# Deformable-convolution layer, additive attention and top-8 expert routing over images

A Trainium2 kernel in raw Bass, and a series of changes to it. Each change is traced through the code, then its result is given.

`program` runs three parts in turn: `first_layer_and_attention`, `route_and_experts` and `combine`, which hand tokens, logits and expert outputs to each other through internal DRAM tensors. In the first part every engine but GpSimd walks its own fixed list of steps, computed by `list_schedule` and `order_of`, and semaphores counted through `Line` order the steps across engines and across neighbouring images. For the deformable convolution, the Vector engine copies four-corner patches from `side_ps` into the two slots of `patch`, and the sync queue stores them in `patches_d`. GpSimd then gathers, for each subblock, 18 runs of 128 elements per partition into one of five slots of `gathered`. The `sample` step multiplies these by `corner_w` and sums nine taps and four corners per channel into `y`, which feeds the chain of mixing, norms, MLP and attention.

## The inputs

The reference program's inputs, by name, type and shape:

~~~text
x: float32 [8, 56, 56, 128]
L0_conv_w_in: float32 [128, 128]
L0_conv_b_in: float32 [128]
L0_conv_dw_w: float32 [128, 1, 3, 3]
L0_conv_dw_b: float32 [128]
L0_conv_bn_g: float32 [128]
L0_conv_bn_b: float32 [128]
L0_conv_bn_m: float32 [128]
L0_conv_bn_v: float32 [128]
L0_conv_w_off: float32 [128, 72]
L0_conv_b_off: float32 [72]
L0_conv_w_msk: float32 [128, 36]
L0_conv_b_msk: float32 [36]
L0_conv_w_out: float32 [128, 128]
L0_conv_b_out: float32 [128]
L0_conv_ln1_g: float32 [128]
L0_conv_ln1_b: float32 [128]
L0_conv_w_fc1: float32 [128, 512]
L0_conv_b_fc1: float32 [512]
L0_conv_w_fc2: float32 [512, 128]
L0_conv_b_fc2: float32 [128]
L0_conv_ln2_g: float32 [128]
L0_conv_ln2_b: float32 [128]
L0_conv_gamma1: float32 [128]
L0_conv_gamma2: float32 [128]
L1_attn_W1: float32 [256, 16]
L1_attn_b1: float32 [16]
L1_attn_w2: float32 [16, 1]
L1_attn_b2: float32 [1]
L1_ffn_gate_w: float32 [64, 128]
L1_ffn_gate_b: float32 [64]
L1_ffn_weight1: float32 [64, 129, 512]
L1_ffn_weight2: float32 [64, 513, 128]
~~~

## The kernel

This version passes the check below. Parts that the changes do not touch are left out, as marked.

~~~python
import concourse.bass as bass
from concourse import mybir
from contextlib import ExitStack
F32 = mybir.dt.float32
I32 = mybir.dt.int32
U32 = mybir.dt.uint32
ALU = mybir.AluOpType
ACT = mybir.ActivationFunctionType
AX_X = mybir.AxisListType.X
P = 128
C = 128
H = W = 56
S = H * W
GROUPS, CG, TAPS = 4, 32, 9
HP = H + 2
PATCHES = HP * HP
NPATCH = (PATCHES + P - 1) // P
SUB = 64
NSUB = S // SUB
SAMPLES = GROUPS // 2 * TAPS
BAND_ROWS = 8
BAND = BAND_ROWS * W
NBAND = H // BAND_ROWS
BAND_SUBS = BAND // SUB
PARAMS = GROUPS // 2 * TAPS * 3
NBLK = (S + P - 1) // P
A = 16
ROWS8 = P // A
CHUNK = 1024
E = 64
K_TOP = 8
HID = 512
EPS = 1e-5
GATHER_SLOTS = 5
X1_SLOTS = 10
TANH_SLOTS = 5
FLOOR_MAGIC = 8388608.0
RSQRT_MAGIC = 1597463007.0
def blk_rows(k):
    return min(P, S - k * P)
def patch_rows(i):
    return min(P, PATCHES - i * P)
def chunks_of(k):
    tiles = k + 1
    n = -(-tiles * P // CHUNK)
    cuts = [tiles * i // n for i in range(n + 1)]
    return [list(range(cuts[i], cuts[i + 1])) for i in range(n)]
def chunk_width(tiles):
    return sum(blk_rows(j) for j in tiles)
EARLY = 5
def key_column(odd, k):
    return (EARLY * P + S) - k * P - blk_rows(k) if odd else k * P
def value_place(odd, k):
    return NBLK + EARLY - 1 - k if odd else k
def x1_place(odd, k):
    return ((NBLK if odd else 0) + k) % X1_SLOTS
def column_in_chunk(odd, tiles, j):
    return key_column(odd, j) - key_column(odd, tiles[-1] if odd else tiles[0])
CHUNK_INDEX = {}
UNIT_INDEX = {}
QUAD_INDEX = {}
# ... lines 62 to 68 left out
CHUNKS, UNITS, QUADS = len(CHUNK_INDEX), len(UNIT_INDEX), len(QUAD_INDEX)
def gather_slot(t):
    return t % GATHER_SLOTS
SLOT_USES = [sum(gather_slot(t) == b for t in range(NSUB)) for b in range(GATHER_SLOTS)]
def slot_use(t):
    return sum(gather_slot(u) == gather_slot(t) for u in range(t))
def last_user(t):
    for u in range(t - 1, t - NSUB - 1, -1):
        if gather_slot(u % NSUB) == gather_slot(t):
            return u
DUE_BLOCKS = 24.6
CHAIN_URGENT = 2
SAMPLE_URGENT = 1
READY = 1.3
SHARE = (1.75, 8, 33)
CHAIN_BEGIN = 0.8
HANDOFF = 0.1
DMA_US = 2.3
TABLE_US = 1.3
GATHER_US = 1.04
CHAIN = ("turn", "mix", "turn_mid", "hidden", "mlp_out", "turn_norm", "keys")
CHAIN_AT = (.0, .1, .27, .37, .5, .75, .85)
SIDE = ("image_in", "project_in", "patches", "conv", "offsets", "route", "logits")
SIDE_READER = {"conv": "act"}
LASTS = {
    ("pe", "image_in"): .6, ("pe", "project_in"): 1.3, ("pe", "patches"): .6, ("pe", "conv"): 11.5, ("pe", "offsets"): 2.5,
    ("pe", "turn"): .45, ("pe", "mix"): 1.5, ("pe", "turn_mid"): .45, ("pe", "hidden"): 2.1, ("pe", "mlp_out"): 1.4,
    ("pe", "turn_norm"): .45, ("pe", "keys"): 1.5, ("pe", "route"): .25, ("pe", "logits"): .3,
    ("dve", "image_in"): .7, ("dve", "project_in"): .7, ("dve", "patches"): .8, ("dve", "offsets"): 3.5, ("dve", "weights"): 2.8,
    ("dve", "sample"): 5.2, ("dve", "turn"): .4, ("dve", "mix"): 3.9, ("dve", "turn_mid"): .4, ("dve", "mlp_out"): 7.2,
    ("dve", "turn_norm"): .4, ("dve", "keys"): .6, ("dve", "mask"): .4, ("dve", "finish"): 4.5, ("dve", "route"): .4, ("dve", "logits"): .4,
    ("act", "conv"): .6, ("act", "offsets"): .3, ("act", "hidden"): .7,
}
def lasts(engine, step):
    what = step[0]
    if (engine, what) in LASTS:
        return LASTS[engine, what]
    if engine == "sp":
        return .1
    if engine == "pool":
        return SAMPLES * GATHER_US
    tiles = chunks_of(step[1])[step[2]]
    w = chunk_width(tiles)
    if what == "unit":
        return w * .00066 + .05 if engine == "pe" else w * .00079 + .19
    if what == "exp":
        return w * .00079 + .25
    q = step[3]
    turned, summed = len(tiles[4 * q:4 * q + 4]), len(tiles[4 * q - 4:4 * q]) if q else 0
    return .13 * turned + .33 * summed + .05 if engine == "pe" else .2 * turned + .2
def due_times():
# ... lines 120 to 128 left out
    for k in range(NBLK):
        due["x_in", k] = k - .02
        begin, pace = k + CHAIN_BEGIN, 1
        due["sample", 2 * k] = k - SAMPLE_URGENT
        if 2 * k + 1 < NSUB:
            due["sample", 2 * k + 1] = k + .5 - SAMPLE_URGENT
        else:
            begin, pace = k + .46, .75
# ... lines 137 to 153 left out
def needs():
    out = {}
    def at(age, engine, what, *place):
        return age, engine, (what, *place)
    def before(engine, what, i, count, ring=1):
        return at(0, engine, what, i - ring) if i >= ring else at(1, engine, what, count - 1)
# ... lines 160 to 162 left out
    for g in range(NBAND):
        used = at(1, "dve", "sample", (g + 1) * BAND_SUBS - 1)
        out["sp", ("image_in", g)] = [before("pe", "image_in", g, NBAND, 2), at(1, "dve", "sample", 2 * g)]
        out["pe", ("image_in", g)] = [at(0, "sp", "image_in", g), at(1, "pe", "conv", NBAND - 1)]
        out["dve", ("image_in", g)] = [at(0, "pe", "image_in", g)]
# ... lines 168 to 176 left out
    for t in range(NPATCH):
        band = min(NBAND - 1, ((t * P + P + HP) // HP - 1) // BAND_ROWS)
        out["pe", ("patches", t)] = [at(0, "dve", "project_in", band)]
        out["dve", ("patches", t)] = [at(0, "pe", "patches", t), before("sp", "patches", t, NPATCH, 2)]
        out["sp", ("patches", t)] = [at(0, "dve", "patches", t), at(2, "dve", "sample", NSUB - 1)]
    for t in range(NSUB):
        last = last_user(t)
# ... lines 184 to 252 left out
def list_schedule(images=6):
# ... lines 254 to 256 left out
    met = {}
    def add(n, engine, step):
        ready[engine].append((n * DUE_BLOCKS + due[step], n, step))
    for n in range(images):
# ... lines 261 to 273 left out
    while True:
# ... lines 275 to 303 left out
        for x in users.get((n, e, step), ()):
            if (x[1] == e) == (what == "free"):
                waiting[x] -= 1
                if not waiting[x]:
                    add(*x)
    if len(times) < images * len(need):
        raise ValueError("the steps wait for each other")
    m = images - 3
    start = times[m, "dve", ("sample", 0)]
    period = times[m + 1, "dve", ("sample", 0)] - start
    return {(e, s): times[m, e, s] - start for e, s in need}, period
def order_of(engine, schedule):
    times, period = schedule
    out = []
    for (e, step), t in times.items():
        if e == engine:
            age = int(t // period)
            if not -1 <= age <= 1:
                raise ValueError("a step is too far from its image")
            out.append((t - age * period, age, step))
    out.sort()
    return [(age, step) for _, age, step in out]
class Line:
    def __init__(self, sem, per_image, step=1):
        self.sem, self.per_image, self.step = sem, per_image, step
    @property
    def lead(self):
        return self.per_image * self.step
    def after(self, image, i):
        return image * self.lead + (self.lead + (i + 1) * self.step)
    def free(self, image, i, ring):
        return self.after(image, i - ring if i >= ring or self.per_image % ring == 0 else -1)
def first_layer_and_attention(nc, io, x2_d, xln2_d, logits_d, patches_d, images):
    with ExitStack() as ctx:
        def sb(name, shape, dt=F32):
            return ctx.enter_context(nc.sbuf_tensor(name, shape, dt))
        def ps(name, shape):
            return ctx.enter_context(nc.psum_tensor(name, shape, F32))
        def sem(name):
            return ctx.enter_context(nc.semaphore(name))
# ... lines 344 to 346 left out
        score_w = sb("score_w", [P, 4, 32])
        grid = sb("grid", [P, BAND_SUBS, 2 * SAMPLES])
        base_index = sb("base_index", [P, SAMPLES])
        chan = sb("chan", [P, 6])
        dw = sb("dw", [P, TAPS])
        taps = sb("taps", [P, TAPS, C])
        bn = sb("bn", [P, 2])
        w_in = sb("w_in", [C, C])
        w_par = sb("w_par", [C, 2, PARAMS])
        b_par = sb("b_par", [P, PARAMS])
        w_out = sb("w_out", [P, 2, C])
        w_fc1 = sb("w_fc1", [C, HID])
        w_fc2 = sb("w_fc2", [P, HID // P, C])
        rows = sb("rows", [1, HID + 2 * C])
        ones = sb("ones", [1, P])
        affine = sb("affine", [P, 6, C])
        w_key = sb("w_key", [C, ROWS8, A])
        w_q = sb("w_q", [C, A])
        w_query = sb("w_query", [C, ROWS8, ROWS8, A])
        tiny = sb("tiny", [P, 3])
        gate_w = sb("gate_w", [C, E])
        gate_b = sb("gate_b", [E, 1])
        x_band = sb("x_band", [112, 2, 4, C])
        x_pad = sb("x_pad", [C, HP, HP])
        xp_flat = sb("xp_flat", [C, PATCHES + HP + 2])
        patch = sb("patch", [P, 2, GROUPS, 4, CG])
        h_band = sb("h_band", [C, BAND])
        xy = sb("xy", [P, BAND_SUBS, SAMPLES, 2])
        cell = sb("cell", [P, BAND_SUBS, SAMPLES, 2])
        flat = sb("flat", [P, BAND_SUBS, SAMPLES])
        mask = sb("mask", [P, BAND_SUBS, SAMPLES])
        upper = sb("upper", [P, BAND_SUBS, SAMPLES])
        lower = sb("lower", [P, BAND_SUBS, SAMPLES])
        stat = sb("stat", [P, BAND_SUBS * 2])
        index = sb("index", [P, NBAND, BAND_SUBS * SAMPLES], I32)
        corner_w = sb("corner_w", [P, NBAND, BAND_SUBS, SAMPLES * 4])
        gathered = sb("gathered", [P, GATHER_SLOTS, SAMPLES * 4 * CG])
        y = sb("y", [P, 2, 2, 2 * CG])
        yT = sb("yT", [P, P])
        x_tok = sb("x_tok", [P, 2, C])
        mid = sb("mid", [P, C])
        midT = sb("midT", [C, P])
        hid = sb("hid", [P, HID // P, P])
        x1 = sb("x1", [P, X1_SLOTS, C])
# ... lines 391 to 412 left out
        chain_ps = ps("chain_ps", [P, 512])
        side_ps = ps("side_ps", [P, 512])
        consts_in = sem("consts_in")
        consts_ready = sem("consts_ready")
# ... lines 417 to 419 left out
        x_band_in = [Line(sem(f"x_band_in{i}"), (NBAND + 1 - i) // 2, 16) for i in range(2)]
        patches_out = [Line(sem(f"patches_out{i}"), (NPATCH + 1 - i) // 2, 16) for i in range(2)]
        x_tok_in = [Line(sem(f"x_tok_in{i}"), (NBLK + 1 - i) // 2, 16) for i in range(2)]
        block_out = [Line(sem(f"block_out{i}"), (NBLK + 1 - i) // 2, 48) for i in range(2)]
        gather_done = [sem(f"gather_done{i}") for i in range(GATHER_SLOTS)]
        def line(name, per_image):
            return Line(sem(name), per_image)
# ... lines 427 to 473 left out
            def period(n, odd, ages=(-1, 0, 1)):
                begin(n)
                for age, step in order_of(name, schedule):
                    if age in ages:
                        task(n - age, odd if age == 0 else not odd, step)
# ... lines 479 to 487 left out
        def _(sp):
# ... lines 489 to 491 left out
                         chan=chan, dw=dw, w_in=w_in, w_par=w_par, b_par=b_par, w_out=w_out, w_fc1=w_fc1,
                         w_fc2=w_fc2, rows=rows, affine=affine, w_key=w_key, w_q=w_q, tiny=tiny, gate_w=gate_w, gate_b=gate_b)
            for name in names:
                sp.dma_start(tiles[name][:], io[name]).then_inc(consts_in, 16)
            for ln in (*x_band_in, *patches_out, *x_tok_in, *block_out):
                nc.sync.sem_inc(ln.sem, ln.lead)
            def task(n, odd, name):
                what, i = name[:2]
                b = i % 2
                if what == "image_in":
                    sp.wait_ge(band_turned.sem, band_turned.free(n, i, 2))
                    sp.dma_start(x_band[:, b], io["x"][bass.ds(n * S + i * BAND, BAND), :]
                                 .rearrange("(q p) c -> p q c", p=112)).then_inc(x_band_in[b].sem, 16)
                elif what == "patches":
                    sp.wait_ge(patch_ready.sem, patch_ready.after(n, i))
                    if i < 2 and not (isinstance(n, int) and n == 0):
                        sp.wait_ge(sampled.sem, sampled.after(n - 1, -1))
                    sp.dma_start(patches_d[int(odd)][i * P:i * P + patch_rows(i), :],
                                 patch[:patch_rows(i), b].rearrange("p g k c -> p (g k c)")).then_inc(patches_out[b].sem, 16)
                elif what == "x_in":
                    sp.wait_ge(mid_ready.sem, mid_ready.free(n, i, 2))
                    sp.dma_start(x_tok[:blk_rows(i), b], io["x"][bass.ds(n * S + i * P, blk_rows(i)), :])\
                        .then_inc(x_tok_in[b].sem, 16)
                elif what == "route":
                    r = blk_rows(i)
                    sp.wait_ge(ln2_ready.sem, ln2_ready.after(n, i))
                    sp.dma_start(x2_d[bass.ds(n * S + i * P, r), :], x2[:r, b]).then_inc(block_out[b].sem, 16)
                    sp.dma_start(xln2_d[bass.ds(n * S + i * P, r), :], xln2[:r, b]).then_inc(block_out[b].sem, 16)
                elif what == "logits":
                    r = blk_rows(i)
                    sp.wait_ge(logits_copied.sem, logits_copied.after(n, i))
                    sp.dma_start(logits_d[bass.ds(n * E, E), i * P:i * P + r], logit[:, b, :r])\
                        .then_inc(block_out[b].sem, 16)
            walk(sp, "sp", task)
            for ln in block_out:
                sp.wait_ge(ln.sem, ln.after(images - 1, ln.per_image - 1))
            for ln in patches_out:
                sp.wait_ge(ln.sem, ln.after(images - 1, ln.per_image - 1))
        @block.gpsimd
        def _(pool):
            def gathers(n, odd):
                for ln in patches_out:
                    pool.wait_ge(ln.sem, ln.after(n, ln.per_image - 1))
                    nc.gpsimd.sem_inc(pool_step, 1)
                for t in range(NSUB):
                    g, tt = divmod(t, BAND_SUBS)
                    b = gather_slot(t)
                    if tt == 0:
                        pool.wait_ge(index_ready.sem, index_ready.after(n, g))
                        nc.gpsimd.sem_inc(pool_step, 1)
                    pool.wait_ge(sampled.sem, sampled.after(n, last_user(t)))
                    nc.gpsimd.sem_inc(pool_step, 1)
                    for j in range(SAMPLES):
                        at = tt * SAMPLES + j
                        pool.indirect_dma_start(
                            gathered[:, b, j * 4 * CG:(j + 1) * 4 * CG], None, patches_flat[int(odd)],
                            bass.IndirectOffsetOnAxis(ap=index[:, g, at:at + 1].bitcast(U32), axis=0),
                        ).then_inc(gather_done[b], 16)
            patches_flat = [d.rearrange("n (g k) -> (n g) k", g=GROUPS) for d in patches_d]
            gathers(0, False)
            if images > 2:
# ... lines 553 to 557 left out
        def _(dve):
            v = nc.vector
            def settle():
                return v.drain()
# ... lines 562 to 573 left out
            for t in range(TAPS):
                v.tensor_scalar(taps[:, t], ident[:], dw[:, t:t + 1], None, ALU.mult)
            for i in range(ROWS8):
                v.tensor_copy(w_query[:, i, i], w_q[:])
            v.tensor_scalar(score_w[:], score_place[:], tiny[:, 1:2], None, ALU.mult)
            v.tensor_tensor(grid[:], grid[:], b_par[:, None, 0:2 * SAMPLES].to_broadcast([P, BAND_SUBS, 2 * SAMPLES]),
                            ALU.add)
            for s in (0, 3):
                v.tensor_tensor(affine[:, s], affine[:, s], affine[:, s + 2], ALU.mult)
                v.tensor_tensor(affine[:, s + 1], affine[:, s + 1], affine[:, s + 2], ALU.mult)
            v.tensor_tensor(bn[:, 1:2], chan[:, 1:2], chan[:, 4:5], ALU.subtract)
            settle()
            def rsqrt(src, r):
                v.tensor_scalar(var[:r], src, EPS, None, ALU.add)
                v.tensor_scalar(newton[:r, 0:1], src, EPS, -0.5, ALU.add, ALU.mult)
                settle()
                v.tensor_scalar(rstd[:r].bitcast(I32), var[:r].bitcast(I32), -0.5, RSQRT_MAGIC, ALU.mult, ALU.add)
                settle()
                for _ in range(3):
                    v.tensor_scalar(newton[:r, 1:2], rstd[:r], rstd[:r], newton[:r, 0:1], ALU.mult, ALU.mult)
                    settle()
                    v.tensor_scalar(rstd[:r], newton[:r, 1:2], 1.5, rstd[:r], ALU.add, ALU.mult)
                    settle()
            def moments(src, r):
                v.bn_stats(bst[:r], src)
                settle()
                v.bn_aggr(mv[:r], bst[:r])
                settle()
                rsqrt(mv[:r, 1:2], r)
            rsqrt(chan[:, 5:6], P)
            v.tensor_tensor(bn[:, 0:1], rstd[:], chan[:, 2:3], ALU.mult)
            settle()
            v.scalar_tensor_tensor(bn[:, 1:2], bn[:, 1:2], bn[:, 0:1], chan[:, 3:4], ALU.mult, ALU.add)
            settle().then_inc(consts_ready, 1)
            def wait(ln, image, i):
                dve.wait_ge(ln.sem, ln.after(image, i))
            def add_norm(src, out, residual, s, r):
                moments(src, r)
                v.scalar_tensor_tensor(ln_a[:r], src, mv[:r, 0:1], affine[:r, s], ALU.subtract, ALU.mult)
                v.tensor_tensor(ln_b[:r], residual, affine[:r, s + 1], ALU.add)
                settle()
            def task(n, odd, name):
                what, i = name[:2]
                b = i % 2
                if what == "image_in":
                    rs = slice(1 + i * BAND_ROWS, 1 + (i + 1) * BAND_ROWS)
                    wait(band_turned, n, i)
                    wait(conv_done, n, -1)
                    v.tensor_copy(x_pad[:, rs, 1:W + 1], side_ps[:, :BAND].rearrange("p (a b) -> p a b", b=W))\
                        .then_inc(band_copied.sem, 1)
                    settle().then_inc(side_read, 1)
                elif what == "project_in":
                    rs = slice(1 + i * BAND_ROWS, 1 + (i + 1) * BAND_ROWS)
                    wait(in_projected, n, i)
                    wait(patch_turned, n, -1)
                    v.tensor_scalar(xp_flat[:, :PATCHES].rearrange("p (a b) -> p a b", b=HP)[:, rs, 1:W + 1], side_ps[:, :BAND].rearrange("p (a b) -> p a b", b=W),
                                    chan[:, 0:1], None, ALU.add)\
                        .then_inc(in_copied.sem, 1)
                    settle().then_inc(side_read, 1)
                elif what == "patches":
                    wait(patch_turned, n, i)
                    dve.wait_ge(patches_out[b].sem, patches_out[b].after(n, i // 2 - 1))
                    v.tensor_copy(patch[:patch_rows(i), b].rearrange("p g k c -> p k g c"),
                                  side_ps[:patch_rows(i)].rearrange("p (k g c) -> p k g c", k=4, g=GROUPS))\
                        .then_inc(patch_ready.sem, 1)
                    settle().then_inc(side_read, 1)
                elif what == "offsets":
                    wait(params_done, n, i)
                    par = side_ps[:, :BAND_SUBS * PARAMS].rearrange("p (t c) -> p t c", c=PARAMS)
                    xyf = xy[:].rearrange("p t s a -> p t (s a)")
                    v.tensor_tensor(xyf, par[:, :, :2 * SAMPLES], grid[:], ALU.add)
                    v.tensor_tensor(mask[:], par[:, :, 2 * SAMPLES:],
                                    b_par[:, None, 2 * SAMPLES:].to_broadcast([P, BAND_SUBS, SAMPLES]), ALU.add)
                    settle().then_inc(side_read, 1)
                    mask9 = mask[:].rearrange("p t (g s) -> p (t g) s", s=TAPS)
                    v.tensor_reduce(stat[:], mask9, AX_X, ALU.max)
                    if i:
                        v.tensor_scalar(xy[:, :, :, 1], xy[:, :, :, 1], float(BAND_ROWS * i), None, ALU.add)
                    settle()
                    v.tensor_tensor(mask9, mask9, stat[:].unsqueeze(2).to_broadcast([P, BAND_SUBS * 2, TAPS]),
                                    ALU.subtract)
                    v.tensor_scalar(xy[:], xy[:], float(HP - 1), 0.0, ALU.min, ALU.max)
                    settle().then_inc(mask_shifted.sem, 1)
                    v.tensor_scalar(cell[:], xy[:], FLOOR_MAGIC, FLOOR_MAGIC, ALU.add, ALU.subtract)
                    settle()
                    above = corner_w[:, i, :, :2 * SAMPLES].rearrange("p t (s a) -> p t s a", a=2)
                    v.tensor_tensor(above, cell[:], xy[:], ALU.is_gt)
                    settle()
                    v.tensor_tensor(cell[:], cell[:], above, ALU.subtract)
                    settle()
                    v.tensor_tensor(xy[:], xy[:], cell[:], ALU.subtract)
                    v.scalar_tensor_tensor(flat[:], cell[:, :, :, 1], float(HP), cell[:, :, :, 0], ALU.mult, ALU.add)
                    settle()
                    v.scalar_tensor_tensor(index[:, i].rearrange("p (t s) -> p t s", s=SAMPLES), flat[:],
                                           float(GROUPS), base_index[:, None, :].to_broadcast([P, BAND_SUBS, SAMPLES]),
                                           ALU.mult, ALU.add)
                    settle().then_inc(index_ready.sem, 1)
                elif what == "weights":
                    wait(mask_exp, n, i)
                    mask9 = mask[:].rearrange("p t (g s) -> p (t g) s", s=TAPS)
                    v.tensor_reduce(stat[:], mask9, AX_X, ALU.add)
                    settle()
                    v.reciprocal(stat[:], stat[:])
                    settle()
                    v.tensor_tensor(mask9, mask9, stat[:].unsqueeze(2).to_broadcast([P, BAND_SUBS * 2, TAPS]), ALU.mult)
                    settle()
                    cw = corner_w[:, i].rearrange("p t (s k) -> p t s k", k=4)
                    v.tensor_tensor(lower[:], mask[:], xy[:, :, :, 1], ALU.mult)
                    settle()
                    v.tensor_tensor(upper[:], mask[:], lower[:], ALU.subtract)
                    v.tensor_tensor(cw[:, :, :, 3], lower[:], xy[:, :, :, 0], ALU.mult)
                    settle()
                    v.tensor_tensor(cw[:, :, :, 1], upper[:], xy[:, :, :, 0], ALU.mult)
                    v.tensor_tensor(cw[:, :, :, 2], lower[:], cw[:, :, :, 3], ALU.subtract)
                    settle()
                    v.tensor_tensor(cw[:, :, :, 0], upper[:], cw[:, :, :, 1], ALU.subtract)
                    settle()
                elif what == "sample":
                    slot = gather_slot(i)
                    g, tt = divmod(i, BAND_SUBS)
                    each = 16 * SAMPLES
                    dve.wait_ge(gather_done[slot], n * (SLOT_USES[slot] * each) + (slot_use(i) + 1) * each)
                    dve.wait_ge(y_turned.sem, y_turned.free(n, i // 2, 2))
                    product = gathered[:, slot].rearrange("p (a c) -> p a c", c=CG)
                    v.tensor_tensor(product, product,
                                    corner_w[:, g, tt].unsqueeze(2).to_broadcast([P, SAMPLES * 4, CG]), ALU.mult)
                    settle()
                    v.tensor_reduce(y[:, i // 2 % 2, b].rearrange("p (g c) -> p g c", c=CG),
                                    product.rearrange("p (g k) c -> p g c k", g=2), AX_X, ALU.add)\
                        .then_inc(sampled.sem, 1)
                elif what == "turn":
                    wait(y_turned, n, i)
                    wait(mixed, n, i - 1)
                    v.tensor_copy(yT[:], chain_ps[:, :P]).then_inc(y_copied.sem, 1)
                elif what == "mix":
                    r = blk_rows(i)
                    wait(mixed, n, i)
                    dve.wait_ge(x_tok_in[b].sem, x_tok_in[b].after(n, i // 2))
                    wait(mid_turned, n, i - 1)
                    add_norm(chain_ps[:r, :C], mid, x_tok[:r, b], 0, r)
                    v.scalar_tensor_tensor(mid[:r], ln_a[:r], rstd[:r], ln_b[:r], ALU.mult, ALU.add)\
                        .then_inc(mid_ready.sem, 1)
                elif what == "turn_mid":
                    r = blk_rows(i)
                    wait(mid_turned, n, i)
                    wait(hid_done, n, i - 1)
                    v.tensor_copy(midT[:, :r], chain_ps[:, :r]).then_inc(mid_copied.sem, 1)
                elif what == "mlp_out":
                    r = blk_rows(i)
                    wait(mlp_done, n, i)
                    wait(quad_used, n, last_use(QUAD_INDEX, i))
                    add_norm(chain_ps[:r, :C], x1, mid[:r], 3, r)
                    v.scalar_tensor_tensor(x1[:r, x1_place(odd, i)], ln_a[:r], rstd[:r], ln_b[:r], ALU.mult, ALU.add)
                    settle()
                    moments(x1[:r, x1_place(odd, i)], r)
                    v.tensor_scalar(values[:r, value_place(odd, i), :C], x1[:r, x1_place(odd, i)], mv[:r, 0:1], rstd[:r], ALU.subtract, ALU.mult)\
                        .then_inc(norm_ready.sem, 1)
                elif what == "turn_norm":
# ... lines 732 to 735 left out
                elif what == "keys":
# ... lines 737 to 741 left out
                    v.tensor_scalar(query[:, i * A:i * A + r // ROWS8], chain_ps[:, P:P + r // ROWS8], tiny[:, 0:1],
                                    None, ALU.add)
                    settle().then_inc(keys_copied.sem, 1)
                elif what == "mask":
# ... lines 746 to 749 left out
                    diagonal = expo[:r, ci % 2, at:at + r]
                    v.tensor_tensor(diagonal, diagonal, earlier[:r, :r], ALU.mult).then_inc(masked.sem, 1)
                elif what == "values":
                    k, c, q = name[1:]
# ... lines 754 to 765 left out
                elif what == "finish":
# ... lines 767 to 769 left out
                    wait(ln2_turned, n, i - 1)
                    v.tensor_scalar(den[:r, 0:1], value_ps[:r, C:C + 1], 1e-10, None, ALU.add)
                    settle()
                    v.reciprocal(den[:r, 1:2], den[:r, 0:1])
                    settle()
                    v.scalar_tensor_tensor(x2[:r, b], value_ps[:r, :C], den[:r, 1:2], x1[:r, x1_place(odd, i)],
                                           ALU.mult, ALU.add)
                    settle().then_inc(x2_ready.sem, 1)
                    moments(x2[:r, b], r)
                    v.tensor_scalar(xln2[:r, b], x2[:r, b], mv[:r, 0:1], rstd[:r], ALU.subtract, ALU.mult)\
                        .then_inc(ln2_ready.sem, 1)
                elif what == "route":
# ... lines 782 to 799 left out
            def wait(ln, image, i):
                act.wait_ge(ln.sem, ln.after(image, i))
# ... lines 802 to 840 left out
        def _(pe):
# ... lines 842 to 850 left out
            def wait(ln, image, i):
                pe.wait_ge(ln.sem, ln.after(image, i))
            def side_free():
                if last_conv:
                    wait(h_ready, *last_conv.pop())
                if side_uses or not (isinstance(earlier_uses[-1], int) and earlier_uses[-1] == 0):
                    pe.wait_ge(side_read, earlier_uses[-1] + len(side_uses))
                side_uses.append(1)
            def turn(out, src, r, cols=P):
                if r < P or cols < P:
                    nc.tensor.sem_inc(pe_step, 1)
                return mm(out, src, ident[:r, :r], is_transpose=True, start=True, stop=True)
            def task(n, odd, name):
# ... lines 864 to 904 left out
                elif what == "turn":
                    wait(sampled, n, min(2 * i + 1, NSUB - 1))
                    wait(keys_copied, n, i - 1)
                    turn(chain_ps[:, :P], y[:, b].rearrange("p a b -> p (a b)"), P).then_inc(y_turned.sem, 1)
                elif what == "mix":
                    r = blk_rows(i)
# ... lines 911 to 918 left out
                elif what == "turn_mid":
                    r = blk_rows(i)
                    wait(mid_ready, n, i)
                    turn(chain_ps[:, :r], mid[:r], r).then_inc(mid_turned.sem, 1)
                elif what == "hidden":
                    r = blk_rows(i)
# ... lines 925 to 937 left out
                elif what == "turn_norm":
                    r = blk_rows(i)
                    wait(norm_ready, n, i)
                    turn(chain_ps[:, :r], values[:r, value_place(odd, i), :C], r).then_inc(norm_turned.sem, 1)
                elif what == "keys":
                    r = blk_rows(i)
# ... lines 944 to 991 left out
                elif what == "route":
                    r = blk_rows(i)
                    side_free()
                    wait(ln2_ready, n, i)
                    turn(side_ps[:, :r], xln2[:r, b], r).then_inc(ln2_turned.sem, 1)
                elif what == "logits":
                    r = blk_rows(i)
                    side_free()
                    wait(ln2_copied, n, i)
                    mm(side_ps[:E, :r], gate_w[:], xln2T[:, :r], start=True, stop=True).then_inc(logits_done.sem, 1)
            def begin(n):
                side_uses.clear()
# ... lines 1004 to 1015 left out
def last_use(index, i):
    if i < EARLY:
        return max(at for (k, *_), at in index.items() if k == i) - len(index)
    return -1
def row_group(k, s):
    cols = blk_rows(k) // 32
    return 4 * (s % cols) + s // cols
def last_quad_of_chunk(ci):
    k, c = [kc for kc, i in CHUNK_INDEX.items() if i == ci % CHUNKS][0]
    return QUAD_INDEX[k, c, -(-len(chunks_of(k)[c]) // 4) - 1] - (QUADS if ci < 0 else 0)
def column_runs(quad):
    whole = sum(blk_rows(j) == P for j in quad)
    runs = [((0, whole), P)] if whole else []
    return runs + [((z, z + 1), blk_rows(quad[z])) for z in range(whole, len(quad))]
ROW_T = 28
ROW_P = S // ROW_T
SLOTS = 4
PER = 4
LOW = -3.0e38
def route_and_experts(nc, io, xln2_d, logits_d, chosen_d, expert_d, images):
    pairs = images * E // P
    with ExitStack() as ctx:
        def sb(name, shape, dt=F32):
            return ctx.enter_context(nc.sbuf_tensor(name, shape, dt))
        def ps(name, shape):
            return ctx.enter_context(nc.psum_tensor(name, shape, F32))
        def sem(name):
            return ctx.enter_context(nc.semaphore(name))
# ... lines 1044 to 1084 left out
        TURNS = ROW_T // 4
        block = ctx.enter_context(nc.Block())
        @block.sync
        def _(sp):
            sp.dma_start(eye[:], io["ident"]).then_inc(eye_in, 16)
            sp.dma_start(bias1[:], io["weight1"][:, C, :].rearrange("e (p c) -> p e c", c=HID // P)).then_inc(eye_in, 16)
            def load_tokens(pr):
                b = pr % 2
                sp.dma_start(score[:, b], logits_d[pr * P:(pr + 1) * P, :]).then_inc(score_in[b], 16)
                for half in range(2):
                    at = (2 * pr + half) * S
                    sp.dma_start(tokens[:, b, half], xln2_d[at:at + S, :].rearrange("(p t) c -> p t c", t=ROW_T))\
                        .then_inc(tokens_in[b], 16)
            def load_experts(first, slot):
                sp.dma_start(w1[:, slot], io["weight1"][bass.ds(first, PER), :C, :].rearrange("e p h -> p e h"))\
                    .then_inc(w_in[slot], 16)
                sp.dma_start(w2[:, slot], io["weight2"][bass.ds(first, PER), :HID, :]
                             .rearrange("e (p c) o -> p e (c o)", c=HID // P)).then_inc(w_in[slot], 16)
            for pr in range(min(2, pairs)):
                load_tokens(pr)
            for slot in range(SLOTS):
                load_experts(slot * PER, slot)
            for pr in range(pairs):
                sp.wait_ge(chosen_ready, pr + 1)
                sp.dma_start(chosen_d[pr * P:(pr + 1) * P, :], chosen[:, pr % 2]).then_inc(chosen_out[pr % 2], 16)
                if pr + 2 < pairs:
                    sp.wait_ge(pooled_done, pr + 1)
                    load_tokens(pr + 2)
            def results(it, slot):
                sp.wait_ge(out_copied, it * SLOTS + (slot + 1))
                sp.dma_start(expert_d[bass.ds(it * (SLOTS * PER) + slot * PER, PER)].rearrange("e b o -> b e o"),
                             outs[:, slot % 2]).then_inc(expert_out[slot % 2], 16)
            with sp.Fori(0, rounds - 1) as it:
                for slot in range(SLOTS):
# ... lines 1119 to 1129 left out
            def settle():
                return v.drain()
# ... lines 1132 to 1176 left out
        def _(act):
            for pr in range(pairs):
                act.wait_ge(top_ready, pr + 1)
                if pr:
                    act.wait_ge(chosen_ready, pr)
                nc.scalar.activation(prob[:], score[:, pr % 2], ACT.Exp, bias=neg[:], accum_out=total[:, 0:1])
                nc.scalar.drain().then_inc(prob_ready, 1)
            with act.Fori(0, rounds) as it:
                for s in range(SLOTS):
                    act.wait_ge(pre_ready, it * SLOTS + (s + 1))
                    nc.scalar.activation(act1[:, s % 2], pre[:, s % 2], ACT.Gelu).then_inc(act_ready, 1)
# ... lines 1188 to 1231 left out
def combine(nc, io, x2_d, chosen_d, expert_d, out, images):
    with ExitStack() as ctx:
        def sb(name, shape, dt=F32):
            return ctx.enter_context(nc.sbuf_tensor(name, shape, dt))
        def sem(name):
            return ctx.enter_context(nc.semaphore(name))
# ... lines 1238 to 1241 left out
        mix_ps = ctx.enter_context(nc.psum_tensor("mix_ps", [P, 8, 512], F32))
# ... lines 1243 to 1248 left out
        QUADS = ROW_T // 4
        block = ctx.enter_context(nc.Block())
        @block.sync
        def _(sp):
            sp.dma_start(expert[:], expert_d).then_inc(expert_in, 16)
            sp.dma_start(bias2[:], io["weight2"][:, HID, :]).then_inc(expert_in, 16)
            for n in range(images):
                b = n % 2
                if n >= 2:
                    sp.wait_ge(added, QUADS * (n - 1))
                    sp.wait_ge(out_done[b], 16 * (n // 2))
                sp.dma_start(picked[:, b], chosen_d[n * E:(n + 1) * E, :]).then_inc(image_in[b], 16)
                sp.dma_start(resid[:, b], x2_d[n * S:(n + 1) * S, :].rearrange("(p t) c -> p (t c)", t=ROW_T))\
                    .then_inc(image_in[b], 16)
        @block.scalar
        def _(act):
            for n in range(images):
                act.wait_ge(added, QUADS * (n + 1))
                act.dma_start(out[n * S:(n + 1) * S, :].rearrange("(p t) c -> p (t c)", t=ROW_T), resid[:, n % 2])\
                    .then_inc(out_done[n % 2], 16)
            for b in range(2):
                act.wait_ge(out_done[b], 16 * ((images + 1 - b) // 2))
        @block.vector
        def _(dve):
            v = nc.vector
            dve.wait_ge(expert_in, 32)
            v.tensor_tensor(expert[:], expert[:], bias2[:, None, :].to_broadcast([E, images, C]), ALU.add)
            v.drain().then_inc(expert_ready, 1)
            for n in range(images):
                for q in range(QUADS):
                    dve.wait_ge(mixed, n * QUADS + q + 1)
                    part = resid[:, n % 2, q * 512:(q + 1) * 512]
                    v.tensor_tensor(part, part, mix_ps[:ROW_P, (n * QUADS + q) % 8], ALU.add).then_inc(added, 1)
        @block.tensor
        def _(pe):
            pe.wait_ge(expert_ready, 1)
            for n in range(images):
                pe.wait_ge(image_in[n % 2], 32 * (n // 2 + 1))
                for q in range(QUADS):
                    u = n * QUADS + q
                    if u >= 8:
                        pe.wait_ge(added, u - 7)
                    for z in range(4):
                        last = nc.tensor.matmul(mix_ps[:ROW_P, u % 8, z * C:(z + 1) * C],
                                                picked[:, n % 2, 4 * q + z::ROW_T], expert[:, n], start=True, stop=True)
                    last.then_inc(mixed, 1)
def layout(inputs):
    import numpy as np
    def f(name):
        return np.asarray(inputs[name], dtype=np.float32)
# ... lines 1299 to 1316 left out
    arrays = {
# ... lines 1318 to 1332 left out
        "affine": np.tile(np.stack([f("L0_conv_" + n) for n in affine])[None], (P, 1, 1)),
        "w_key": np.tile(w1[C:, None, :], (1, ROWS8, 1)),
        "w_q": w1[:C],
        "tiny": np.stack([np.tile(f("L1_attn_b1"), ROWS8), np.tile(f("L1_attn_w2")[:, 0], ROWS8),
                          np.tile(f("L1_attn_b2"), P)], 1),
# ... lines 1338 to 1343 left out
def program(nc, io, out, images):
    x2_d = nc.dram_tensor("x2_d", [images * S, C], F32, kind="Internal").ap()
    xln2_d = nc.dram_tensor("xln2_d", [images * S, C], F32, kind="Internal").ap()
    logits_d = nc.dram_tensor("logits_d", [images * E, S], F32, kind="Internal").ap()
    chosen_d = nc.dram_tensor("chosen_d", [images * E, S], F32, kind="Internal").ap()
    patches_d = [nc.dram_tensor(f"patches_{parity}", [PATCHES, GROUPS * 4 * CG], F32, kind="Internal").ap()
                 for parity in ("even", "odd")]
    expert_d = nc.dram_tensor("expert_d", [E, images, C], F32, kind="Internal").ap()
    first_layer_and_attention(nc, io, x2_d, xln2_d, logits_d, patches_d, images)
    route_and_experts(nc, io, xln2_d, logits_d, chosen_d, expert_d, images)
    combine(nc, io, x2_d, chosen_d, expert_d, out, images)
def kernel(**inputs):
    import numpy as np
    import concourse.bacc as bacc
    from concourse.bass_utils import run_bass_kernel_spmd as run
    images = inputs["x"].shape[0]
    arrays = layout(inputs)
    nc = bacc.Bacc("TRN2", target_bir_lowering=False, num_devices=1)
    io = {k: nc.dram_tensor(f"in_{k}", a.shape, F32, kind="ExternalInput").ap() for k, a in arrays.items()}
    out = nc.dram_tensor("out_x", (images * S, C), F32, kind="ExternalOutput").ap()
    program(nc, io, out, images)
    r = run(nc, [{f"in_{k}": a for k, a in arrays.items()}], core_ids=[0])
    return np.asarray(r.results[0]["out_x"]).reshape(inputs["x"].shape)
~~~

## The check

Each version is built for the chip and then run in the instruction-level simulator with its race detector on. The run must end, and the outputs must be finite and agree with the reference within bounds. A version can fail by a data race (a PSUM bank conflict among them), a semaphore race, a deadlock, NaN or inf, wrong values, a read of memory that it has not written, or a refusal by the build. The simulator fills memory that was never written with NaN and refuses most reads of bytes that still belong to an earlier tile.

## Change 1, to the kernel above

~~~diff
--- before.py
+++ after.py
@@ -32,6 +32,7 @@
 HID = 512
 EPS = 1e-5
 GATHER_SLOTS = 5
+PIECE = 3
 X1_SLOTS = 10
 TANH_SLOTS = 5
 FLOOR_MAGIC = 8388608.0
@@ -369,7 +370,7 @@
         x_band = sb("x_band", [112, 2, 4, C])
         x_pad = sb("x_pad", [C, HP, HP])
         xp_flat = sb("xp_flat", [C, PATCHES + HP + 2])
-        patch = sb("patch", [P, 2, GROUPS, 4, CG])
+        patch = sb("patch", [P, 2, GROUPS, CG, 4])
         h_band = sb("h_band", [C, BAND])
         xy = sb("xy", [P, BAND_SUBS, SAMPLES, 2])
         cell = sb("cell", [P, BAND_SUBS, SAMPLES, 2])
@@ -633,8 +634,8 @@
                 elif what == "patches":
                     wait(patch_turned, n, i)
                     dve.wait_ge(patches_out[b].sem, patches_out[b].after(n, i // 2 - 1))
-                    v.tensor_copy(patch[:patch_rows(i), b].rearrange("p g k c -> p k g c"),
-                                  side_ps[:patch_rows(i)].rearrange("p (k g c) -> p k g c", k=4, g=GROUPS))\
+                    v.tensor_copy(patch[:patch_rows(i), b].rearrange("p g c k -> p (g c) k"),
+                                  side_ps[:patch_rows(i)].rearrange("p (k a) -> p a k", k=4))\
                         .then_inc(patch_ready.sem, 1)
                     settle().then_inc(side_read, 1)
                 elif what == "offsets":
~~~

The change declares `patch` with channel before corner, rewrites the copy from `side_ps` to fill that order, and adds an unused constant `PIECE`. Two things are to be checked: whether the element order that reaches `patches_d` and `gathered` is the one that the `sample` step's `product` view assumes, and whether the copy's two views pair each channel and corner correctly.

`patch` now stores group, channel, corner, so within a group channel c and corner k sit at 4c + k. The DMA's `rearrange("p g k c -> p (g k c)")` binds names to dimensions by place and flattens the row as stored. `patches_flat` cuts each row into four runs of 128, and each indirect DMA puts one run per partition into `gathered`. The `sample` step still has `product = gathered[:, slot].rearrange("p (a c) -> p a c", c=CG)`, which takes corner k and channel c from 32k + c. Position 32 holds channel 8, corner 0; it is multiplied by corner 1's weight and added to channel 0. Channel 0 of `y` therefore collects, per run, positions 0, 32, 64 and 96: corner 0 of channels 0, 8, 16 and 24.

The copy's destination is 128 by 4 with its first index 32g + c, and its source `"p (k a) -> p a k"` is 128 by 4 with a = 32g + c. Each pair lands correctly, so the fault lies in the unchanged reader. `PIECE` is read nowhere. No wait changes, so the run ends with channels mixed in `y` and wrong outputs.

Verdict: it gives wrong values.

Result: the version gave wrong values.

~~~text
output 0 (8, 56, 56, 128): relative error 2.821e-01 (under 2e-2 is asked for); farthest at (3, 1, 16, 71): 6.343843460083008 for 33.96278381347656
~~~

## Change 2, to the kernel above

~~~diff
--- before.py
+++ after.py
@@ -369,7 +369,7 @@
         x_band = sb("x_band", [112, 2, 4, C])
         x_pad = sb("x_pad", [C, HP, HP])
         xp_flat = sb("xp_flat", [C, PATCHES + HP + 2])
-        patch = sb("patch", [P, 2, GROUPS, 4, CG])
+        patch = sb("patch", [P, 2, GROUPS, CG, 4])
         h_band = sb("h_band", [C, BAND])
         xy = sb("xy", [P, BAND_SUBS, SAMPLES, 2])
         cell = sb("cell", [P, BAND_SUBS, SAMPLES, 2])
~~~

The change swaps the last two dimensions in the declaration of `patch`, from `4, CG` to `CG, 4`, and leaves every use of it as it was. Two things are to be checked: whether the `patches` copy's destination view has the same shape as its `side_ps` source view, and whether each row written to `patches_d` has the order that the `sample` step reads.

The copy's destination is `patch[:patch_rows(i), b].rearrange("p g k c -> p k g c")`. With `patch` declared `GROUPS, CG, 4`, k is bound to the 32-wide dimension and c to the 4-wide one, so the view is 32 by 4 by 4 with steps 4, 128 and 1. The source view of `side_ps` is 4 by 4 by 32. The shapes differ, but both hold 512 elements, which meets the exact write count that the Trainium skill demands on its page "DVE: scalar operands, raw-bit mode, write accounting and state across instructions". The elements pair in stream order: source element 4, which is corner 0, group 0, channel 4, goes to offset 128, the start of group 1.

The DMA flattens each row as stored, and `patches_flat` gives group g the offsets 128g to 128g + 127. The `sample` step reads corner k and channel c at 32k + c. Offset 4 should hold corner 0, channel 4 of group 0; it received source element 16, channel 16. Offset 8 received element 32, channel 0 of group 1. Every wait is still met, so `y` is summed from finite values of wrong channels and groups, and the output is wrong.

Verdict: it gives wrong values.

Result: the version gave wrong values.

~~~text
output 0 (8, 56, 56, 128): relative error 2.981e-01 (under 2e-2 is asked for); farthest at (1, 14, 20, 80): -40.553340911865234 for -6.002835273742676
~~~

## Change 3, to the kernel above

This one passes the check and is taken as given; later changes start from it.

~~~diff
--- before.py
+++ after.py
@@ -507,7 +507,7 @@
                     if i < 2 and not (isinstance(n, int) and n == 0):
                         sp.wait_ge(sampled.sem, sampled.after(n - 1, -1))
                     sp.dma_start(patches_d[int(odd)][i * P:i * P + patch_rows(i), :],
-                                 patch[:patch_rows(i), b].rearrange("p g k c -> p (g k c)")).then_inc(patches_out[b].sem, 16)
+                                 patch[:patch_rows(i), b].rearrange("p g c k -> p (g c k)")).then_inc(patches_out[b].sem, 16)
                 elif what == "x_in":
                     sp.wait_ge(mid_ready.sem, mid_ready.free(n, i, 2))
                     sp.dma_start(x_tok[:blk_rows(i), b], io["x"][bass.ds(n * S + i * P, blk_rows(i)), :])\
~~~

## Change 4, on top of change 3

~~~diff
--- before.py
+++ after.py
@@ -7,6 +7,7 @@
 ALU = mybir.AluOpType
 ACT = mybir.ActivationFunctionType
 AX_X = mybir.AxisListType.X
+AX_XY = mybir.AxisListType.XY
 P = 128
 C = 128
 H = W = 56
@@ -32,6 +33,7 @@
 HID = 512
 EPS = 1e-5
 GATHER_SLOTS = 5
+PIECE = 3
 X1_SLOTS = 10
 TANH_SLOTS = 5
 FLOOR_MAGIC = 8388608.0
@@ -369,7 +371,7 @@
         x_band = sb("x_band", [112, 2, 4, C])
         x_pad = sb("x_pad", [C, HP, HP])
         xp_flat = sb("xp_flat", [C, PATCHES + HP + 2])
-        patch = sb("patch", [P, 2, GROUPS, 4, CG])
+        patch = sb("patch", [P, 2, GROUPS, CG, 4])
         h_band = sb("h_band", [C, BAND])
         xy = sb("xy", [P, BAND_SUBS, SAMPLES, 2])
         cell = sb("cell", [P, BAND_SUBS, SAMPLES, 2])
@@ -694,12 +696,15 @@
                     each = 16 * SAMPLES
                     dve.wait_ge(gather_done[slot], n * (SLOT_USES[slot] * each) + (slot_use(i) + 1) * each)
                     dve.wait_ge(y_turned.sem, y_turned.free(n, i // 2, 2))
-                    product = gathered[:, slot].rearrange("p (a c) -> p a c", c=CG)
-                    v.tensor_tensor(product, product,
-                                    corner_w[:, g, tt].unsqueeze(2).to_broadcast([P, SAMPLES * 4, CG]), ALU.mult)
+                    product = gathered[:, slot].rearrange("p (j c k) -> p j c k", c=CG, k=4)
+                    weight = corner_w[:, g, tt].rearrange("p (j k) -> p j k", k=4)
+                    for lo in range(0, SAMPLES, PIECE):
+                        part = product[:, lo:lo + PIECE]
+                        v.tensor_tensor(part, part, weight[:, lo:lo + PIECE].unsqueeze(2)
+                                        .to_broadcast([P, PIECE, CG, 4]), ALU.mult)
                     settle()
                     v.tensor_reduce(y[:, i // 2 % 2, b].rearrange("p (g c) -> p g c", c=CG),
-                                    product.rearrange("p (g k) c -> p g c k", g=2), AX_X, ALU.add)\
+                                    product.rearrange("p (g t) c k -> p g c t k", g=2), AX_XY, ALU.add)\
                         .then_inc(sampled.sem, 1)
                 elif what == "turn":
                     wait(y_turned, n, i)
~~~

The change declares `patch` with the corner innermost and rewrites the `sample` step to multiply in pieces and reduce over `AX_XY` in that layout, leaving the `patches` copy as it was. Two things are to be checked: whether that copy's destination view of `patch` matches the shape of its `side_ps` source, and whether `gathered` holds the corner-innermost order that `product` assumes.

The `patches` copy still writes `patch[:patch_rows(i), b].rearrange("p g k c -> p k g c")`. On `GROUPS, CG, 4` that binds k to 32 and c to 4, a view of 32 by 4 by 4 with steps 4, 128 and 1. The source names 4 corners, 4 groups and 32 channels. Both have 512 elements, so the stream is neither short nor long, but it pairs the nth of one with the nth of the other. Source elements 0 to 3 are corner 0 of channels 0 to 3 in group 0; they land at offsets 0 to 3. Element 4, channel 4, lands at offset 128, inside group 1.

The DMA flattens `patch` as stored, and a gathered run is 128 consecutive elements of one group. `product` now reads channel c, corner k at 4c + k, so offsets 0 to 3 are taken as the four corners of channel 0. They hold one corner of four channels. `weight` scales channels 1 to 3 as if they were corners, and the `AX_XY` sum adds them into channel 0 of `y`. The counts on every semaphore stay right, and the values do not.

Verdict: it gives wrong values.

Result: the version gave wrong values.

~~~text
output 0 (8, 56, 56, 128): relative error 2.810e-01 (under 2e-2 is asked for); farthest at (2, 5, 17, 24): -36.422935485839844 for 0.8873987197875977
~~~
